# A change to a kernel

A Trainium2 kernel in raw Bass. Each change is traced through the code before it is run; then its result is given, and at the end why.

## The inputs

The reference program's inputs, by name, type and shape:

~~~text
x: float32 [4096, 128]
adj: float32 [4096, 4096]
L0_gnn_W: float32 [128, 256]
L0_gnn_b: float32 [128]
L1_gnn_W: float32 [128, 128]
L1_gnn_b: float32 [128]
L2_gnn_W_msg: float32 [128, 128]
L2_gnn_b_msg: float32 [128]
L2_gnn_W_ih: float32 [384, 128]
L2_gnn_W_hh: float32 [384, 128]
L2_gnn_b_ih: float32 [384]
L2_gnn_b_hh: float32 [384]
L3_gnn_W1: float32 [128, 128]
L3_gnn_b1: float32 [128]
L3_gnn_W2: float32 [128, 128]
L3_gnn_b2: float32 [128]
~~~

## The kernel

This version passes the check below. Parts that the changes do not touch are left out, as marked.

~~~python
import concourse.bass as bass
from concourse import mybir
from contextlib import ExitStack
P = 128
N = 4096
BLK = 512
TPB = BLK // P
NB = N // BLK
NT = N // P
LAYERS = 5
UK = 2
UNITS = N // P // UK
SLOTS = 8
STAGED = 4
TOPK = 4
GSLOTS = 4
(IDENT, W_SELF, W_NEIGH, W_L1, W_MSG, W_IR, W_IZ, W_IN, W_HR, W_HZ, W_HN, W_LAP1, W_LAP2,
 ROW_L1, ROW_LAP1, ROW_LAP2) = range(16)
(C_L0, C_MSG, C_IR, C_IZ, C_IN, C_HR, C_HZ, C_HN) = range(8)
PACK = 16 * P + 8
class Steps:
    def __init__(self, eng, sem):
        self.eng, self.sem, self.base, self.n = eng, sem, 0, 0
    def add(self, ins):
        ins.then_inc(self.sem, 1)
        self.n += 1
    def value(self):
        return self.base + self.n
    def settle(self):
        self.eng.wait_ge(self.sem, self.value())
    def turn(self, base):
        self.base, self.n = base, 0
def behind_units(at_units, steps):
    groups = {}
    for u, step in zip(at_units, steps):
        groups.setdefault(u, []).append(step)
    return {u: lambda group=group: [step() for step in group] for u, group in groups.items()}
def loaded_value(q, u):
    return 16 * (UNITS // SLOTS * q + u // SLOTS + 1)
WHOLE = {1: (3, 7, 11, 15), 2: (3, 7, 11, 15), 3: (3, 7, 11, 15), 4: (7, 15)}
WHOLE_BESIDE_SCANS = (*range(10), 14, 15)
SPLIT_FIRST = (7, 10, 14)
def whole_units(p, b):
    at_start = isinstance(b, int) and b == 0
    if p == 0:
        return [u for u in range(UNITS) if at_start or u not in SPLIT_FIRST]
    return WHOLE_BESIDE_SCANS if p == 4 and at_start else WHOLE[p]
def split_units(p, b):
    return [u for u in range(UNITS) if u not in whole_units(p, b)]
def staged_slot(p, b, u):
    return split_units(p, b).index(u) % STAGED
def split_count(p, b, u):
    ahead = sum(len(split_units(a, c)) for a in range(p) for c in range(NB))
    if not isinstance(b, int) or b > 0:
        ahead = len(split_units(p, 0)) + len(split_units(p, 1)) * (b - 1) + ahead
    return ahead + split_units(p, b).index(u) + 1
def before(p, b):
    return (p, b - 1) if not isinstance(b, int) or b > 0 else (p - 1, NB - 1)
def used_before(p, b, u):
    slot, same = staged_slot(p, b, u), [x for x in split_units(p, b) if x < u]
    if not any(staged_slot(p, b, x) == slot for x in same):
        p, b = before(p, b)
        same = split_units(p, b)
    held = [x for x in same if staged_slot(p, b, x) == slot]
    return UNITS * (NB * p + b) + held[-1] + 1 if held else None
def whole_count(p, u):
    return sum(len(WHOLE[a]) for a in range(1, p)) + WHOLE[p].index(u) + 1
def gnn_stack(nc, x_in, at_in, pack_in, scaled_rows, out):
    fp32, bf16, u32 = mybir.dt.float32, mybir.dt.bfloat16, mybir.dt.uint32
    ALU, ACT = mybir.AluOpType, mybir.ActivationFunctionType
    ctx = ExitStack()
    with ctx:
        def sb(name, shape, dt=fp32):
            return ctx.enter_context(nc.sbuf_tensor(name, shape, dt))
        def sem(name):
            return ctx.enter_context(nc.semaphore(name))
        r32 = mybir.dt.float32r
        place = [(nc.sbuf_base + 31) // 32 * 32]
        def at(name, shape, dt, offset):
            return nc.alloc_sbuf_tensor_at(name, shape, dt, offset=offset)
        def take(name, kib):
            place[0] += kib * 1024
            ctx.enter_context(nc.sbuf_tensor(name, [P, kib * 256], fp32))
            return place[0] - kib * 1024
# ... lines 85 to 92 left out
        X = sb("X", [P, NB, TPB, P])
        G_last = at("G_last", [P, NB, TPB, P], fp32, last_at)
        G_first_hi = at("G_first_hi", [P, len(SPLIT_FIRST), UK, P], r32, last_at)
        G_first_lo = at("G_first_lo", [P, len(SPLIT_FIRST), UK, P], r32, last_at + 8192)
        HT = sb("HT", [P, NB, BLK])
        ring = sb("ring", [P, SLOTS, UK, BLK])
        A_hi = sb("A_hi", [P, STAGED, UK, BLK], r32)
        A_lo = sb("A_lo", [P, STAGED, UK, BLK], r32)
        G_whole = sb("G_whole", [P, 4, UK, P])
        pack = sb("pack", [P, PACK])
        colsum = sb("colsum", [P, TPB, BLK])
        rows_T = sb("rows_T", [P, BLK])
        gate_z = colsum[:, 2, :]
        cand = colsum[:, 3, :]
        nat = sb("nat", [P, TPB, P])
        folded = nat[:, :, :].rearrange("p t f -> p (t f)")
# ... lines 109 to 114 left out
        rstd = sb("rstd", [P, TPB])
        degree = sb("degree", [P, NB, TPB])
        deg_pair = sb("deg_pair", [P, 2, TPB])
        deg_root = sb("deg_root", [P, 2, TPB])
        inv_root = sb("inv_root", [P, NB, 2, TPB])
        ssum = sb("ssum", [P, TPB])
        norm = sb("norm", [P, TPB])
        neg_sq = sb("neg_sq", [P, NT])
        sq_aug = colsum[0:3, :, :].bitcast(bf16).rearrange("p t (b n) -> p (t b) n", n=BLK)
        part_hi = sb("part_hi", [3, BLK], bf16)
        part_mid = sb("part_mid", [3, BLK], bf16)
        rest = sb("rest", [3, BLK])
        mixed = sb("mixed", [3, BLK])
        ones3 = sb("ones3", [3, P], bf16)
        halves = sb("halves", [P, 3])
        ones = sb("ones", [P, 1])
        eps_ln = sb("eps_ln", [P, 1])
        eps_d2 = sb("eps_d2", [P, 1])
        gate_bias = sb("gate_bias", [P, 2])
        best = rows_T[:, 0:NT * 8].rearrange("p (t e) -> p t e", e=8)
        best_at = sb("best_at", [P, NT, 8], u32)
        picks = sb("picks", [P, GSLOTS, TOPK], u32)
        simil = sb("simil", [P, NT, TOPK])
        deg2 = sb("deg2", [P, NT])
        root2 = sb("root2", [P, NT])
        d2inv = sb("d2inv", [P, NT])
        ps = ctx.enter_context(nc.psum_tensor("ps", [P, 8, BLK], fp32))
        TB, GB, AUX = 2, 3, 4
        w = lambda i: pack[:, i * P:(i + 1) * P]
        col = lambda i: pack[:, 16 * P + i:16 * P + i + 1]
        ident = w(IDENT)
        flat = lambda t, b: t[:, b, :, :].rearrange("p t f -> p (t f)")
        pack_loaded, rest_loaded, consts_set = sem("pack_loaded"), sem("rest_loaded"), sem("consts_set")
        x_loaded = [sem(f"x_loaded{b}") for b in range(NB)]
        at_loaded = [sem(f"at_loaded{s}") for s in range(SLOTS)]
        used, summed = sem("used"), sem("summed")
        upper_ready, lower_ready = sem("upper_ready"), sem("lower_ready")
        whole_ready = sem("whole_ready")
        firsthi_ready, firstlo_ready = sem("firsthi_ready"), sem("firstlo_ready")
        rowsT_ready, nat_full = sem("rowsT_ready"), sem("nat_full")
        stats_ready, std_ready, hn_ready = sem("stats_ready"), sem("std_ready"), sem("hn_ready")
        hT_full, hTs_ready, g_full, g_ready = sem("hT_full"), sem("hTs_ready"), sem("g_full"), sem("g_ready")
        ghi_ready = sem("ghi_ready")
        raw_full, raw_ready = sem("raw_full"), sem("raw_ready")
        colsum_ready, degree_full = sem("colsum_ready"), sem("degree_full")
        pair_ready, root_ready, inv_ready = sem("pair_ready"), sem("root_ready"), sem("inv_ready")
        v_ready, ss_ready, ssmax_ready, norm_ready = sem("v_ready"), sem("ss_ready"), sem("ssmax_ready"), sem("norm_ready")
        gates_full, rz_ready, t_ready, n_ready, u_ready = (
            sem("gates_full"), sem("rz_ready"), sem("t_ready"), sem("n_ready"), sem("u_ready"))
        z_ready, zT_full, z2_ready, sqrow_full, aug_ready = (
            sem("z_ready"), sem("zT_full"), sem("z2_ready"), sem("sqrow_full"), sem("aug_ready"))
        ztile_ready, half_full, half_out, scanned = sem("ztile_ready"), sem("half_full"), sem("half_out"), sem("scanned")
        clamp_ready, dist_ready, simil_ready, deg2_ready, root2_ready = (
            sem("clamp_ready"), sem("dist_ready"), sem("simil_ready"), sem("deg2_ready"), sem("root2_ready"))
        last_ready, lasthi_ready, lastlo_ready = sem("last_ready"), sem("lasthi_ready"), sem("lastlo_ready")
        zss_ready, negsq_ready = sem("zss_ready"), sem("negsq_ready")
        d2_ready, scaled_ready = sem("d2_ready"), sem("scaled_ready")
        rows_stored = sem("rows_stored")
        gathered = [sem(f"gathered{s}") for s in range(GSLOTS)]
        picks_ready = sem("picks_ready")
        weighted, x_final, out_stored = sem("weighted"), sem("x_final"), sem("out_stored")
        bias_ready, dve_step = sem("bias_ready"), sem("dve_step")
        SPARES = 8
        spare = sb("spare", [P, 3 * SPARES])
        holds = [0]
        def hold(eng, semaphore, value):
            eng.wait_ge(semaphore, value)
            if isinstance(value, int):
                return
            holds[0] += 1
            at = lambda e: spare[:, e * SPARES + holds[0] % SPARES:e * SPARES + holds[0] % SPARES + 1]
            if eng is nc.vector:
                nc.vector.memset(at(0), 0.0)
            elif eng is nc.scalar:
                nc.scalar.activation(at(1), ones[:, :], ACT.Copy)
            else:
                nc.gpsimd.tensor_tensor(at(2), ones[:, :], ones[:, :], ALU.add)
        pair_bank = lambda c: (c + 4) % 8
        acc_bank = lambda p, b: b % 2 + (4 if p == 4 else 0)
        first_hn, first_hTs = (hn, nat), (hTs, rows_T)
        first_hT, first_G = (TB, AUX), (GB, AUX + 1)
        block = ctx.enter_context(nc.Block())
        @block.sync
        def _(sp):
            def load_x(b):
                sp.dma_start(X[:, b, :, :], x_in[:, b, :, :]).then_inc(x_loaded[b], 16)
            def load_unit(q, u):
                sp.dma_start(ring[:, u % SLOTS, :, :], at_in[q, u, :, :, :]).then_inc(at_loaded[u % SLOTS], 16)
            def load_first(b, u_from=0):
                for u in range(u_from, UNITS):
                    last = UNITS * b + u - SLOTS
                    sp.wait_ge(used, last + 1)
                    sp.wait_ge(summed, last + 1)
                    load_unit(b, u)
            def load_block(p, b):
                for u in range(UNITS):
                    (lp, lb), lu = ((p, b), u - SLOTS) if u >= SLOTS else (before(p, b), u + UNITS - SLOTS)
                    held = UNITS * (NB * lp + lb) + lu + 1
                    if lp == 0:
                        sp.wait_ge(used, held)
                        sp.wait_ge(summed, held)
                    elif lu in whole_units(lp, lb):
                        sp.wait_ge(used, held)
                    else:
                        sp.wait_ge(lower_ready, split_count(lp, lb, lu))
                    load_unit(b, u)
            load_x(0)
            sp.dma_start(pack[:, 0:3 * P], pack_in[:, 0:3 * P]).then_inc(pack_loaded, 16)
            load_x(1)
            for u in range(SLOTS):
                load_unit(0, u)
                if u + 2 < NB:
                    load_x(u + 2)
            sp.dma_start(pack[:, 3 * P:PACK], pack_in[:, 3 * P:PACK]).then_inc(rest_loaded, 16)
            load_first(0, SLOTS)
            with sp.Fori(1, NB) as b:
                load_first(b)
            for p in range(1, LAYERS - 1):
                load_block(p, 0)
                with sp.Fori(1, NB) as b:
                    load_block(p, b)
            def send(b):
                sp.wait_ge(x_final, b + 1)
                sp.dma_start(out[b, :, :, :], X[:, b, :, :]).then_inc(out_stored, 16)
            load_block(4, 0)
            load_block(4, 1)
            with sp.Fori(2, NB) as b:
                load_block(4, b)
                send(b - 2)
            send(NB - 2)
            send(NB - 1)
            sp.wait_ge(out_stored, 16 * NB)
        @block.tensor
        def _(pe):
            mm = nc.tensor.matmul
            def first_block(b, after):
                acc = ps[:, acc_bank(0, b), :]
                if isinstance(b, int):
                    pe.wait_ge(hTs_ready, 1)
                else:
                    pe.wait_ge(rowsT_ready, b - 1)
                mm(acc, w(W_SELF), HT[:, b, :], start=True, stop=False)
                for u in range(UNITS):
                    if isinstance(b, int) and u % 2 == 0:
                        pe.wait_ge(g_ready, u // 2 + 1)
                    if u in split_units(0, b):
                        i, slot = SPLIT_FIRST.index(u), staged_slot(0, b, u)
                        pe.wait_ge(firstlo_ready, len(SPLIT_FIRST))
                        pe.wait_ge(lower_ready, split_count(0, b, u))
                        for k in range(UK):
                            mm(acc, G_first_hi[:, i, k, :], A_hi[:, slot, k, :], start=False, stop=False)
                            mm(acc, G_first_hi[:, i, k, :], A_lo[:, slot, k, :], start=False, stop=False)
                            last = mm(acc, G_first_lo[:, i, k, :], A_hi[:, slot, k, :], start=False, stop=False)
                        last.then_inc(used, 1)
                        if u in after:
                            after[u]()
                        continue
                    pe.wait_ge(at_loaded[u % SLOTS], loaded_value(b, u))
                    for k in range(UK):
                        last = mm(acc, G_first[:, u // 2, u % 2 * UK + k, :], ring[:, u % SLOTS, k, :],
                                  start=False, stop=(u == UNITS - 1 and k == UK - 1))
                    last.then_inc(used, 1)
                    if u in after:
                        after[u]()
            def split_block(p, b, after):
                q = NB * p + b
                odd = 1 if p == 4 else p % 2
                acc = ps[:, acc_bank(p, b), :]
                pe.wait_ge(rowsT_ready, q - 1)
                for u in range(UNITS):
                    m, whole = u // 2, u in whole_units(p, b)
                    if isinstance(b, int):
                        if p == 4 and b == 0:
                            pe.wait_ge(last_ready if whole else lastlo_ready, m + 1)
                        elif p == 4:
                            pe.wait_ge(lastlo_ready, NB)
                        elif whole:
                            pe.wait_ge(whole_ready, whole_count(p, u))
                        else:
                            pe.wait_ge(g_ready, NB * p + m + 1)
                    if whole:
                        pe.wait_ge(at_loaded[u % SLOTS], loaded_value(q, u))
                    else:
                        pe.wait_ge(lower_ready, split_count(p, b, u))
                    for k in range(UK):
                        kk = u % 2 * UK + k
                        begin, end = u == 0 and k == 0, u == UNITS - 1 and k == UK - 1
                        if whole:
                            G = G_last[:, m, kk, :] if p == 4 else G_whole[:, WHOLE[p].index(u), k, :]
                            last = mm(acc, G, ring[:, u % SLOTS, k, :], start=begin, stop=end)
                        else:
                            slot = staged_slot(p, b, u)
                            hi, lo = A_hi[:, slot, k, :], A_lo[:, slot, k, :]
                            mm(acc, G_hi[odd][:, m, kk, :], hi, start=begin, stop=False)
                            mm(acc, G_hi[odd][:, m, kk, :], lo, start=False, stop=False)
                            last = mm(acc, G_lo[odd][:, m, kk, :], hi, start=False, stop=end)
                    last.then_inc(used, 1)
                    if u in after:
                        after[u]()
            def to_natural(p, b):
                q = NB * p + b
                if p == 2:
                    pe.wait_ge(u_ready, b + 1)
                    src = cand
                else:
                    pe.wait_ge(rowsT_ready, q + 1)
                    src = rows_T
                if p == 3 and not (isinstance(b, int) and b == 0):
                    pe.wait_ge(z2_ready, b)
                elif p == 4:
                    if not (isinstance(b, int) and b == 0):
                        pe.wait_ge(x_final, b)
                else:
                    pe.wait_ge(hTs_ready, q + NB)
                for n in range(TPB):
                    last = nc.tensor.transpose(ps[:, TB, n * P:(n + 1) * P], src[:, n * P:(n + 1) * P], ident)
                last.then_inc(nat_full, 1)
            def h_transposes(h):
                pe.wait_ge(hn_ready, h + 1)
                pe.wait_ge(hTs_ready, h)
                for n in range(TPB):
                    last = nc.tensor.transpose(ps[:, TB, n * P:(n + 1) * P], hn[:, n, :], ident)
                last.then_inc(hT_full, 1)
            def first_transposes(b):
                pe.wait_ge(hn_ready, b + 1)
                if b >= 2:
                    pe.wait_ge(hTs_ready, b - 1)
                for n in range(TPB):
                    last = nc.tensor.transpose(ps[:, first_hT[b % 2], n * P:(n + 1) * P],
                                               first_hn[b % 2][:, n, :], ident)
                last.then_inc(hT_full, 1)
            def first_operand(b):
                pe.wait_ge(hTs_ready, b + 1)
                if b >= 2:
                    pe.wait_ge(g_ready, b - 1)
                for n in range(TPB):
                    last = mm(ps[:, first_G[b % 2], n * P:(n + 1) * P],
                              first_hTs[b % 2][:, n * P:(n + 1) * P], w(W_NEIGH), start=True, stop=True)
                last.then_inc(g_full, 1)
            def operand(h, weight, raw=None):
# ... lines 355 to 359 left out
                last.then_inc(g_full, 1)
                if raw is not None:
                    for n in range(TPB):
                        last = mm(ps[:, AUX, n * P:(n + 1) * P], hTs[:, n * P:(n + 1) * P], w(raw),
                                  start=True, stop=True)
                    last.then_inc(raw_full, 1)
            def degree_sums(b):
                pe.wait_ge(colsum_ready, b + 1)
                if not (isinstance(b, int) and b == 0):
                    pe.wait_ge(pair_ready, b)
                for n in range(TPB):
                    last = mm(ps[:, AUX, n:n + 1], folded[:, n * P:(n + 1) * P], ones[:, :],
                              start=True, stop=True)
                last.then_inc(degree_full, 1)
            def gates(b):
                pe.wait_ge(rowsT_ready, 2 * NB + b + 1)
                if isinstance(b, int) and b == 0:
                    pe.wait_ge(pair_ready, NB)
                else:
                    pe.wait_ge(raw_ready, b)
                for n, (wi, wh) in enumerate(((W_IR, W_HR), (W_IZ, W_HZ))):
# ... lines 381 to 384 left out
            def z_transposes(b):
                pe.wait_ge(z_ready, b + 1)
                for n in range(TPB):
                    last = nc.tensor.transpose(ps[:, TB, n * P:(n + 1) * P], nat[:, n, :], ident)
                last.then_inc(zT_full, 1)
            def square_row(b):
                pe.wait_ge(z2_ready, b + 1)
                if isinstance(b, int) and b == 0:
                    pe.wait_ge(g_ready, 4 * NB)
                else:
                    pe.wait_ge(aug_ready, b)
                mm(ps[0:3, GB, :], halves[:, :], hTs[:, :], start=True, stop=True).then_inc(sqrow_full, 1)
            def steps(p, b):
                h = NB * (p + 1) + b
                natural = lambda: to_natural(p, b)
                layernormed = lambda: h_transposes(h)
                return ((lambda: (degree_sums(b), natural()), layernormed, lambda: operand(h, W_L1)),
                        (natural, layernormed, lambda: operand(h, W_MSG)),
                        (lambda: gates(b), natural, layernormed, lambda: operand(h, W_LAP1, W_LAP2)),
                        (natural, lambda: z_transposes(b), lambda: square_row(b)),
                        (natural,))[p]
            def over(at_units, p, b):
                return behind_units(at_units, steps(p, b))
# ... lines 408 to 412 left out
            def next_operand(b):
                if b + 1 < NB:
                    first_transposes(b + 1)
                first_operand(b)
            first_block(0, {2 * b - 2: lambda b=b: next_operand(b) for b in range(1, NB)})
            pe.wait_ge(rest_loaded, 16)
            with pe.Fori(1, NB) as b:
                first_block(b, over(PE_FIRST, 0, b - 1))
            for p in range(1, 4):
                split_block(p, 0, over(PE_TURN[p - 1], p - 1, NB - 1))
                with pe.Fori(1, NB) as b:
                    split_block(p, b, over(PE_AT[p], p, b - 1))
            def pair_columns(c, zt):
                mm(ps[:, pair_bank(c), :], zt, HT[:, c, :], start=True, stop=False)
                return mm(ps[:, pair_bank(c), :], ones3[:, :], sq_aug[:, c, :], start=False, stop=True)
            def pair_rows(t, odd):
                pe.wait_ge(ztile_ready, t)
                for half in range(2):
                    pe.wait_ge(half_out, 2 * t + half - 1)
                    for c in range(4 * half, 4 * half + 4):
                        last = pair_columns(c, (gate_r, hTs)[odd][:, 0:P])
                    last.then_inc(half_full, 1)
            def first_pairs(columns):
                for c in columns:
                    pe.wait_ge(aug_ready, c + 1)
                    last = pair_columns(c, HT[:, 0, 0:P])
                    if c % 4 == 3:
                        last.then_inc(half_full, 1)
# ... lines 441 to 447 left out
            pair_rows(1, 1)
            with pe.Fori(1, NT // 2) as pair:
                t = 2 * pair
                pair_rows(t, 0)
# ... lines 452 to 454 left out
            split_block(4, 1, over(PE_TURN[4], 4, 0))
            with pe.Fori(2, NB) as b:
                split_block(4, b, over(PE_AT[4], 4, b - 1))
            for step in steps(4, NB - 1):
                step()
        @block.scalar
        def _(act):
            def f(out_ap, in_ap, func, **k):
                return nc.scalar.activation(out_ap, in_ap, func, **k)
            def copy_out(p, b):
                q = NB * p + b
                act.wait_ge(used, UNITS * (q + 1))
                if p or not isinstance(b, int):
                    act.wait_ge(nat_full, q)
                if p == 0:
                    ins = f(rows_T[:, :], ps[:, acc_bank(p, b), :], ACT.Relu, bias=col(C_L0))
                elif p == 2:
                    ins = f(rows_T[:, :], ps[:, acc_bank(p, b), :], ACT.Relu, bias=col(C_MSG))
                else:
                    ins = f(rows_T[:, :], ps[:, acc_bank(p, b), :], ACT.Copy)
                ins.then_inc(rowsT_ready, 1)
            def roots(h, odd=0):
                act.wait_ge(stats_ready, h + 1)
                f(std[:, odd, :], meanvar[:, odd, :, 1], ACT.Sqrt, bias=eps_ln[:, :]).then_inc(std_ready, 1)
            def rectify(h, b, p):
                act.wait_ge(hT_full, h + 1)
                if p in (0, 2):
                    f(HT[:, b, :], ps[:, TB, :], ACT.Relu)
                f(hTs[:, :], ps[:, TB, :], ACT.Relu).then_inc(hTs_ready, 1)
            def operand_out(h, b, p):
                act.wait_ge(g_full, h + 1)
                if p == 2:
                    last = f(flat(G_hi[0], b), ps[:, GB, :], ACT.Copy)
                else:
                    hold(act, inv_ready, b + 1)
                    for n in range(TPB):
                        last = f(G_hi[1][:, b, n, :], ps[:, GB, n * P:(n + 1) * P], ACT.Copy,
                                 scale=inv_root[:, b, 1 if p == 1 else 0, n:n + 1])
                last.then_inc(ghi_ready, 1)
                if p == 3:
                    act.wait_ge(raw_full, b + 1)
                    f(flat(G_last, b), ps[:, AUX, :], ACT.Copy).then_inc(raw_ready, 1)
            def degree_roots(b):
                act.wait_ge(pair_ready, b + 1)
                f(deg_root[:, :, :], deg_pair[:, :, :], ACT.Sqrt).then_inc(root_ready, 1)
            def squares(p, b):
                act.wait_ge(v_ready if p == 1 else z_ready, b + 1)
                for n in range(TPB):
                    last = f(gate_r[:, n * P:(n + 1) * P], nat[:, n, :], ACT.Square,
                             accum_out=ssum[:, n:n + 1] if p == 1 else neg_sq[:, bass.ds(b * TPB + n, 1)])
                last.then_inc(ss_ready if p == 1 else zss_ready, 1)
            def norms(b):
                act.wait_ge(ssmax_ready, b + 1)
                f(norm[:, :], ssum[:, :], ACT.Sqrt).then_inc(norm_ready, 1)
            def sigmoids(b):
                act.wait_ge(gates_full, b + 1)
                act.wait_ge(bias_ready, 1)
                f(gate_r[:, :], ps[:, AUX, :], ACT.Sigmoid, bias=gate_bias[:, 0:1])
                f(gate_z, ps[:, AUX + 1, :], ACT.Sigmoid, bias=gate_bias[:, 1:2]).then_inc(rz_ready, 1)
            def candidate(b):
                act.wait_ge(t_ready, b + 1)
                f(hTs[:, :], cand, ACT.Tanh, bias=col(C_IN)).then_inc(n_ready, 1)
            def z_out(b):
                act.wait_ge(zT_full, b + 1)
                f(HT[:, b, :], ps[:, TB, :], ACT.Copy)
                f(hTs[:, :], ps[:, TB, :], ACT.Square).then_inc(z2_ready, 1)
            def scale_neighbours(b, k):
                hold(act, gathered[k], 16 * TOPK * (b + 1))
                for r in range(TOPK):
                    last = f(landing[:, k, r, :], landing[:, k, r, :], ACT.Copy,
                             scale=simil[:, bass.ds(TPB * b + k, 1), r])
                last.then_inc(scaled_ready, 1)
            def steps(p, b):
                h = NB * (p + 1) + b
                tail = (lambda: roots(h), lambda: rectify(h, b, p + 1), lambda: operand_out(h, b, p + 1))
                out_of = lambda: copy_out(p, b)
                return ((out_of, lambda: degree_roots(b), *tail),
                        (out_of, lambda: squares(1, b), lambda: norms(b), *tail),
                        (out_of, lambda: sigmoids(b), lambda: candidate(b), *tail),
                        (out_of, lambda: squares(3, b), lambda: z_out(b)),
                        (out_of, *(lambda k=k: scale_neighbours(b, k) for k in range(TPB))))[p]
            def over(at_units, p, b):
                return behind_units(at_units, steps(p, b))
            def upper_block(p, b, after):
                for u in range(UNITS):
                    if u in split_units(p, b):
                        act.wait_ge(at_loaded[u % SLOTS], loaded_value(NB * p + b, u))
                        if used_before(p, b, u) is not None:
                            act.wait_ge(used, used_before(p, b, u))
                        f(A_hi[:, staged_slot(p, b, u), :, :], ring[:, u % SLOTS, :, :],
                          ACT.Copy).then_inc(upper_ready, 1)
                    if u in after:
                        after[u]()
            def first_rectify(b):
                act.wait_ge(hT_full, b + 1)
                if b >= 2:
                    act.wait_ge(g_full, b - 1)
                f(HT[:, b, :], ps[:, first_hT[b % 2], :], ACT.Relu)
                f(first_hTs[b % 2][:, :], ps[:, first_hT[b % 2], :], ACT.Relu).then_inc(hTs_ready, 1)
            def first_operand_out(b):
                act.wait_ge(g_full, b + 1)
                f(flat(G_first, b), ps[:, first_G[b % 2], :], ACT.Copy).then_inc(g_ready, 1)
# ... lines 557 to 564 left out
            act.wait_ge(g_ready, NB)
            for i, u in enumerate(SPLIT_FIRST):
                f(G_first_hi[:, i, :, :], G_first[:, u // 2, u % 2 * UK:u % 2 * UK + UK, :],
                  ACT.Copy).then_inc(firsthi_ready, 1)
            act.wait_ge(rest_loaded, 16)
            with act.Fori(1, NB) as b:
                upper_block(0, b, over(ACT_FIRST, 0, b - 1))
            for p in range(1, 4):
                upper_block(p, 0, over(ACT_TURN[p - 1], p - 1, NB - 1))
                with act.Fori(1, NB) as b:
                    upper_block(p, b, over(ACT_AT[p], p, b - 1))
            out_of, row_squares, z_copies = steps(3, NB - 1)
# ... lines 577 to 579 left out
            def stage_tile(t, odd):
                if not (isinstance(t, int) and t <= 2):
                    act.wait_ge(half_full, 2 * t - 2)
                f((gate_r, hTs)[odd][:, 0:P], HT[:, :, :].rearrange("p b (t n) -> p (b t) n", n=P)[:, t, :],
                  ACT.Copy).then_inc(ztile_ready, 1)
            def pair_out(t, odd):
                if not (isinstance(t, int) and t < 2):
                    act.wait_ge(scanned, t - 1)
                for half in range(2):
                    hold(act, half_full, 2 * t + half + 1)
                    bank = pair_bank(4 * half)
                    f(scores[odd][:, half * (N // 2):(half + 1) * (N // 2)],
                      ps[:, bank:bank + 4, :].rearrange("p c n -> p (c n)"), ACT.Identity,
                      scale=2.0, bias=neg_sq[:, bass.ds(t, 1)]).then_inc(half_out, 1)
            def similarity(b):
                rows = simil[:, bass.ds(TPB * b, TPB), :]
                hold(act, clamp_ready, b + 1)
                f(rows, rows, ACT.Sqrt, scale=-1.0, bias=eps_d2[:, :]).then_inc(dist_ready, 1)
                hold(act, dist_ready, b + 1)
                f(rows, rows, ACT.Exp, scale=-0.5).then_inc(simil_ready, 1)
            def new_roots(b):
                rows = bass.ds(TPB * b, TPB)
                hold(act, deg2_ready, b + 1)
                f(root2[:, rows], deg2[:, rows], ACT.Sqrt).then_inc(root2_ready, 1)
            def scale_last(b):
                hold(act, d2_ready, b + 1)
                for n in range(TPB):
                    last = f(G_last[:, b, n, :], G_last[:, b, n, :], ACT.Copy,
                             scale=d2inv[:, bass.ds(TPB * b + n, 1)])
                last.then_inc(last_ready, 1)
                hold(act, last_ready, b + 1)
                f(flat(G_hi[1], b), flat(G_last, b), ACT.Copy).then_inc(lasthi_ready, 1)
            def tiles_out(b):
                behind = (similarity, new_roots, scale_last, None)
                for k in range(TPB):
                    t = TPB * b + k
                    pair_out(t, k % 2)
                    if not isinstance(t, int) or t + 2 < NT:
                        stage_tile(t + 2, k % 2)
                    if behind[k] and not (isinstance(b, int) and b == 0):
                        behind[k](b - 1)
            act.wait_ge(sqrow_full, NB)
# ... lines 622 to 624 left out
            tiles_out(0)
            with act.Fori(1, NB - 1) as b:
                tiles_out(b)
            last = NB - 1
# ... lines 629 to 638 left out
            upper_block(4, 1, over(ACT_TURN[4], 4, 0))
            with act.Fori(2, NB) as b:
                upper_block(4, b, over(ACT_AT[4], 4, b - 1))
            for step in steps(4, NB - 1):
                step()
        @block.vector
        def _(dve):
            v = nc.vector
            own = Steps(dve, dve_step)
            def rows_of(t, b):
                return flat(t, b)
            def statistics(h, b, odd=0):
                for n in range(TPB):
                    last = v.bn_stats(stats[:, odd, n, :], X[:, b, n, :])
                own.add(last)
                hold(dve, dve_step, own.value())
                for n in range(TPB):
                    last = v.bn_aggr(meanvar[:, odd, n, :], stats[:, odd, n, :])
                last.then_inc(stats_ready, 1)
            def normalise(h, b, odd=0, rows=hn, ahead=1):
                dve.wait_ge(std_ready, h + 1)
                own.add(v.reciprocal(rstd[:, :], std[:, odd, :]))
                own.settle()
                if not isinstance(h, int) or h >= ahead:
                    dve.wait_ge(hT_full, h + 1 - ahead)
                for n in range(TPB):
                    last = v.tensor_scalar(rows[:, n, :], X[:, b, n, :], meanvar[:, odd, n, 0:1],
                                           rstd[:, n:n + 1], ALU.subtract, ALU.mult)
                last.then_inc(hn_ready, 1)
            def operand_rest(b, p):
                odd = p % 2
                dve.wait_ge(ghi_ready, NB * (p - 1) + b + 1)
                if p == 2:
                    last = v.tensor_tensor(flat(G_lo[odd], b), ps[:, GB, :], flat(G_hi[odd], b).bitcast(fp32),
                                           ALU.subtract)
                else:
                    for n in range(TPB):
                        last = v.scalar_tensor_tensor(
                            G_lo[odd][:, b, n, :], ps[:, GB, n * P:(n + 1) * P],
                            inv_root[:, b, 1 if p == 1 else 0, n:n + 1],
                            G_hi[odd][:, b, n, :].bitcast(fp32), ALU.mult, ALU.subtract)
                last.then_inc(g_ready, 1)
            def sum_pieces(b, after):
                if not (isinstance(b, int) and b == 0):
                    dve.wait_ge(colsum_ready, b)
                for u in range(UNITS):
                    dve.wait_ge(at_loaded[u % SLOTS], loaded_value(b, u))
                    half = colsum[:, u % 2 * UK:u % 2 * UK + UK, :]
                    if u < 2:
                        ins = v.tensor_copy(half, ring[:, u % SLOTS, :, :])
                    else:
                        dve.wait_ge(summed, UNITS * b + u - 1)
                        ins = v.tensor_tensor(half, half, ring[:, u % SLOTS, :, :], ALU.add)
                    ins.then_inc(summed, 1)
                    if u in split_units(0, b):
                        lower(0, b, u)
                    if u in after:
                        after[u]()
                dve.wait_ge(summed, UNITS * (b + 1))
                own.add(v.tensor_tensor(colsum[:, 0:2, :], colsum[:, 0:2, :], colsum[:, 2:4, :], ALU.add))
                own.settle()
                if isinstance(b, int) and b == 0:
                    dve.wait_ge(hT_full, NB)
                else:
                    dve.wait_ge(degree_full, b)
                v.tensor_tensor(folded, colsum[:, 0, :], colsum[:, 1, :], ALU.add).then_inc(colsum_ready, 1)
            def degrees(b):
                dve.wait_ge(degree_full, b + 1)
                if not (isinstance(b, int) and b == 0):
                    dve.wait_ge(root_ready, b)
                v.tensor_copy(degree[:, b, :], ps[:, AUX, 0:TPB])
                v.tensor_copy(deg_pair[:, 0, :], ps[:, AUX, 0:TPB])
                v.tensor_scalar(deg_pair[:, 1, :], ps[:, AUX, 0:TPB], 1.0, None, ALU.add).then_inc(pair_ready, 1)
            def inverse_roots(b):
                dve.wait_ge(root_ready, b + 1)
                v.reciprocal(inv_root[:, b, :, :], deg_root[:, :, :]).then_inc(inv_ready, 1)
            def add_rows(p, b):
                dve.wait_ge(nat_full, NB * p + b + 1)
                own.add(v.tensor_tensor(rows_of(X, b), rows_of(X, b), ps[:, TB, :], ALU.add))
                hold(dve, dve_step, own.value())
            def l1_rows(b):
                q = NB + b
                dve.wait_ge(nat_full, q + 1)
                sums = nat[:, :, :].rearrange("p t f -> p (t f)")
                own.add(v.tensor_tensor(sums, rows_of(G_lo[1], b).bitcast(fp32), ps[:, TB, :], ALU.add))
                own.settle()
                own.add(v.tensor_tensor(sums, sums, rows_of(G_hi[1], b).bitcast(fp32), ALU.add))
                own.settle()
                for n in range(TPB):
                    last = v.scalar_tensor_tensor(nat[:, n, :], nat[:, n, :], inv_root[:, b, 1, n:n + 1],
                                                  w(ROW_L1), ALU.mult, ALU.add)
                last.then_inc(v_ready, 1)
            def square_floor(b):
                dve.wait_ge(ss_ready, b + 1)
                v.tensor_scalar(ssum[:, :], ssum[:, :], 1e-24, None, ALU.max).then_inc(ssmax_ready, 1)
            def add_unit_rows(b):
                dve.wait_ge(norm_ready, b + 1)
                own.add(v.reciprocal(rstd[:, :], norm[:, :]))
                own.settle()
                for n in range(TPB):
                    last = v.scalar_tensor_tensor(X[:, b, n, :], nat[:, n, :], rstd[:, n:n + 1], X[:, b, n, :],
                                                  ALU.mult, ALU.add)
                own.add(last)
                hold(dve, dve_step, own.value())
            def reset(b):
                dve.wait_ge(rz_ready, b + 1)
                own.add(v.scalar_tensor_tensor(cand, ps[:, AUX + 3, :], col(C_HN), gate_r[:, :],
                                               ALU.add, ALU.mult))
                own.settle()
                v.tensor_tensor(cand, cand, ps[:, AUX + 2, :], ALU.add).then_inc(t_ready, 1)
            def update(b):
                dve.wait_ge(n_ready, b + 1)
                own.add(v.tensor_tensor(cand, HT[:, b, :], hTs[:, :], ALU.subtract))
                own.settle()
                own.add(v.tensor_tensor(cand, cand, gate_z, ALU.mult))
                own.settle()
                v.tensor_tensor(cand, cand, hTs[:, :], ALU.add).then_inc(u_ready, 1)
# ... lines 756 to 795 left out
            def over(at_units, p, b):
                return behind_units(at_units, steps(p, b))
            def lower(p, b, u):
                slot = staged_slot(p, b, u)
                dve.wait_ge(upper_ready, split_count(p, b, u))
                v.tensor_tensor(A_lo[:, slot, :, :], ring[:, u % SLOTS, :, :],
                                A_hi[:, slot, :, :].bitcast(fp32), ALU.subtract).then_inc(lower_ready, 1)
            def lower_block(p, b, after):
                for u in range(UNITS):
                    if u in split_units(p, b):
                        lower(p, b, u)
                    if u in after:
                        after[u]()
            def whole_rows(p, j):
                u = WHOLE[p][j]
                m, kk = u // 2, u % 2 * UK
                dve.wait_ge(used, UNITS * NB * p)
                dve.wait_ge(g_ready, NB * p + m + 1)
                v.tensor_tensor(G_whole[:, j, :, :], G_hi[p % 2][:, m, kk:kk + UK, :].bitcast(fp32),
                                G_lo[p % 2][:, m, kk:kk + UK, :].bitcast(fp32), ALU.add).then_inc(whole_ready, 1)
            def with_whole_rows(p, after):
                both = dict(after)
                for j, u in enumerate(WHOLE_AT[p]):
                    first = after.get(u, lambda: None)
                    both[u] = lambda j=j, first=first: (first(), whole_rows(p, j))
                return both
            def counted(loop, bodies, expected, first=1):
                start = own.value()
                with loop as b:
                    own.turn(start + (b - first) * expected)
                    bodies(b)
                    assert own.n == expected, own.n
                return start
            def first_rows(b):
                if b + 1 < NB:
                    dve.wait_ge(x_loaded[b + 1], 16)
                    statistics(b + 1, b + 1, (b + 1) % 2)
                normalise(b, b, b % 2, first_hn[b % 2], 2)
# ... lines 834 to 839 left out
            sum_pieces(0, {2 * b - 4: lambda b=b: first_rows(b) for b in range(2, NB)})
            for i, u in enumerate(SPLIT_FIRST):
                dve.wait_ge(firsthi_ready, i + 1)
                v.tensor_tensor(G_first_lo[:, i, :, :], G_first[:, u // 2, u % 2 * UK:u % 2 * UK + UK, :],
                                G_first_hi[:, i, :, :].bitcast(fp32), ALU.subtract).then_inc(firstlo_ready, 1)
            dve.wait_ge(rest_loaded, 16)
            v.tensor_tensor(gate_bias[:, :], pack[:, 16 * P + C_IR:16 * P + C_IR + 2],
                            pack[:, 16 * P + C_HR:16 * P + C_HR + 2], ALU.add).then_inc(bias_ready, 1)
            start = counted(dve.Fori(1, NB), lambda b: sum_pieces(b, over(DVE_FIRST, 0, b - 1)), DVE_STEPS[0])
            own.turn(start + (NB - 1) * DVE_STEPS[0])
            for p in range(1, 4):
                lower_block(p, 0, with_whole_rows(p, over(DVE_TURN[p - 1], p - 1, NB - 1)))
                start = counted(dve.Fori(1, NB),
                                lambda b: lower_block(p, b, over(DVE_AT[p], p, b - 1)), DVE_STEPS[p])
                own.turn(start + (NB - 1) * DVE_STEPS[p])
            for step in steps(3, NB - 1):
                step()
            def scan(t):
                dve.wait_ge(half_out, 2 * t + 2)
                row = scores[t % 2][:, :]
                own.add(v.max(best[:, t, :], row))
                own.settle()
                v.max_index(best_at[:, t, :], best[:, t, :], row).then_inc(scanned, 1)
            def clamp(b):
                own.settle()
                v.tensor_scalar(simil[:, TPB * b:TPB * (b + 1), :], best[:, TPB * b:TPB * (b + 1), 0:TOPK],
                                0.0, None, ALU.min).then_inc(clamp_ready, 1)
            def new_degrees(b):
                rows = slice(TPB * b, TPB * (b + 1))
                dve.wait_ge(simil_ready, b + 1)
                own.add(v.reduce_sum(deg2[:, rows], simil[:, rows, :], axis=mybir.AxisListType.X))
                own.settle()
                v.tensor_tensor(deg2[:, rows], deg2[:, rows], degree[:, b, :], ALU.add).then_inc(deg2_ready, 1)
            def new_inverse(b):
                rows = slice(TPB * b, TPB * (b + 1))
                dve.wait_ge(root2_ready, b + 1)
                v.reciprocal(d2inv[:, rows], root2[:, rows]).then_inc(d2_ready, 1)
            def last_rest(b):
                dve.wait_ge(lasthi_ready, b + 1)
                v.tensor_tensor(flat(G_lo[1], b), flat(G_last, b), flat(G_hi[1], b).bitcast(fp32),
                                ALU.subtract).then_inc(lastlo_ready, 1)
# ... lines 881 to 887 left out
            def weigh(b, k):
                dve.wait_ge(scaled_ready, TPB * b + k + 1)
                slot = landing[:, k, :, :]
                own.add(v.tensor_tensor(slot[:, 0:2, :], slot[:, 0:2, :], slot[:, 2:4, :], ALU.add))
                own.settle()
                v.tensor_tensor(near[:, k, :], slot[:, 0, :], slot[:, 1, :], ALU.add).then_inc(weighted, 1)
            def last_rows(b):
                dve.wait_ge(weighted, TPB * b + TPB)
                dve.wait_ge(nat_full, 4 * NB + b + 1)
                own.add(v.tensor_tensor(nat[:, :, :].rearrange("p t f -> p (t f)"), near[:, :, :].rearrange("p t f -> p (t f)"),
                                        ps[:, TB, :], ALU.add))
                own.settle()
                for n in range(TPB):
                    last = v.scalar_tensor_tensor(nat[:, n, :], nat[:, n, :],
                                                  d2inv[:, bass.ds(b * TPB + n, 1)],
                                                  w(ROW_LAP2), ALU.mult, ALU.add)
                own.add(last)
                own.settle()
                v.tensor_tensor(rows_of(X, b), rows_of(X, b), nat[:, :, :].rearrange("p t f -> p (t f)"),
                                ALU.add).then_inc(x_final, 1)
            lower_block(4, 0, {0: lambda: (scan(NT - 2), last_rest(NB - 2)),
                               9: lambda: (scan(NT - 1), clamp(NB - 1)),
                               11: lambda: new_degrees(NB - 1), 13: lambda: new_inverse(NB - 1),
                               14: lambda: last_rest(NB - 1)})
            lower_block(4, 1, over(DVE_TURN[4], 4, 0))
            start = counted(dve.Fori(2, NB),
                            lambda b: lower_block(4, b, over(DVE_AT[4], 4, b - 1)), DVE_STEPS[4], 2)
            own.turn(start + (NB - 2) * DVE_STEPS[4])
            for step in steps(4, NB - 1):
                step()
        @block.gpsimd
        def _(pool):
            g = nc.gpsimd
            g.memset(ones3[:, :], 1.0)
            g.memset(halves[:, :], -0.5)
            g.memset(ones[:, :], 1.0)
            g.memset(eps_ln[:, :], 1e-5)
            g.memset(eps_d2[:, :], 1e-10).then_inc(consts_set, 1)
            for b in range(NB):
                pool.wait_ge(last_ready, b + 1)
                pool.dma_start(scaled_rows.rearrange("(b t p) f -> b p t f", t=TPB, p=P)[b],
                               G_last[:, b, :, :]).then_inc(rows_stored, 16)
            pool.wait_ge(rows_stored, 16 * NB)
            pool.wait_ge(scanned, NT)
            def gather(t, k):
                if not (isinstance(t, int) and t < GSLOTS):
                    pool.wait_ge(weighted, t - GSLOTS + 1)
                g.tensor_copy(picks[:, k, :], best_at[:, t, 0:TOPK]).then_inc(picks_ready, 1)
                hold(pool, picks_ready, t + 1)
                for r in range(TOPK):
                    pool.indirect_dma_start(
                        out=landing[:, k, r, :], out_offset=None, in_=scaled_rows,
                        in_offset=bass.IndirectOffsetOnAxis(ap=picks[:, k, r:r + 1], axis=0),
                    ).then_inc(gathered[k], 16)
            for k in range(GSLOTS):
                gather(k, k)
            with pool.Fori(1, NT // GSLOTS) as turn:
                for k in range(GSLOTS):
                    gather(GSLOTS * turn + k, k)
PE_FIRST, ACT_FIRST, DVE_FIRST = (0, 7, 10), (0, 1, 7, 10, 13), (5, 7, 9, 15)
PE_AT = {1: (0, 10, 11), 2: (0, 6, 10, 11), 3: (0, 6, 9), 4: (2,)}
ACT_AT = {1: (4, 7, 8, 10, 13, 15), 2: (0, 5, 6, 11, 13, 14), 3: (2, 6, 10), 4: (2, 3, 7, 8, 11)}
DVE_AT = {1: (4, 6, 8, 11, 15), 2: (5, 7, 9, 11, 14), 3: (3, 14), 4: (3, 6, 8, 11, 14)}
PE_TURN = {0: (0, 9, 10), 1: (0, 10, 11), 2: (0, 5, 10, 11), 4: (3,)}
ACT_TURN = {0: (1, 7, 10, 12, 13), 1: (4, 7, 8, 11, 13, 15), 2: (0, 5, 6, 11, 13, 14), 4: (2, 9, 12, 15, 15)}
DVE_TURN = {0: (3, 6, 9, 13), 1: (4, 5, 8, 11, 15), 2: (5, 6, 8, 11, 14), 4: (10, 13, 15, 15, 15)}
WHOLE_AT = {1: (2, 3, 10, 15), 2: (2, 4, 11, 15), 3: (1, 4, 11, 15)}
DVE_STEPS = (4, 6, 6, 7, 6)
def kernel(**inputs):
    import numpy as np
    import concourse.bacc as bacc
    from concourse.bass_utils import run_bass_kernel_spmd
    fp32 = mybir.dt.float32
    get = lambda n: np.asarray(inputs[n])
    x = np.ascontiguousarray(get("x").reshape(NB, TPB, P, P).transpose(2, 0, 1, 3))
    at = np.ascontiguousarray(get("adj").reshape(NB, BLK, UNITS, UK, P).transpose(0, 2, 4, 3, 1))
    w0, w1, wm = get("L0_gnn_W"), get("L1_gnn_W"), get("L2_gnn_W_msg")
    wi, wh = get("L2_gnn_W_ih"), get("L2_gnn_W_hh")
    bi, bh = get("L2_gnn_b_ih").reshape(3, P), get("L2_gnn_b_hh").reshape(3, P)
    mats = [np.eye(P, dtype=np.float32), w0[:, :P].T, w0[:, P:].T, w1.T, wm.T]
    mats += [wi[g * P:(g + 1) * P].T for g in range(3)] + [wh[g * P:(g + 1) * P].T for g in range(3)]
    mats += [get("L3_gnn_W1"), get("L3_gnn_W2")]
    mats += [np.broadcast_to(get(n), (P, P)) for n in ("L1_gnn_b", "L3_gnn_b1", "L3_gnn_b2")]
    cols = [get("L0_gnn_b"), get("L2_gnn_b_msg"), bi[0], bi[1], bi[2], bh[0], bh[1], bh[2]]
    pack = np.ascontiguousarray(np.concatenate(mats + [c.reshape(P, 1) for c in cols], axis=1))
    nc = bacc.Bacc("TRN2", target_bir_lowering=False, num_devices=1, dynamic_dma_scratch_size=8192)
    arrays = {"x_rows": x, "adj_t": at, "packed": pack}
    aps = [nc.dram_tensor(n, a.shape, fp32, kind="ExternalInput").ap() for n, a in arrays.items()]
    scaled_rows = nc.dram_tensor("scaled_rows", (N, P), fp32, kind="Internal").ap()
    out = nc.dram_tensor("out_rows", (NB, P, TPB, P), fp32, kind="ExternalOutput").ap()
    gnn_stack(nc, *aps, scaled_rows, out)
    r = run_bass_kernel_spmd(nc, [arrays], core_ids=[0])
    got = r.results[0]["out_rows"]
    return np.ascontiguousarray(got.transpose(0, 2, 1, 3)).reshape(N, P)
~~~

## The check

Each version is built for the chip and then run in the instruction-level simulator with its race detector on. The run must end, and the outputs must be finite and agree with the reference within bounds. A version can fail by a data race, a semaphore race, a deadlock, NaN or inf, wrong values, a read of memory that it has not written, or a refusal by the build. The simulator fills memory that was never written with NaN and refuses most reads of bytes that still belong to an earlier tile.

## Change 1, to the kernel above

~~~diff
--- before.py
+++ after.py
@@ -39,7 +39,7 @@
     return 16 * (UNITS // SLOTS * q + u // SLOTS + 1)
 WHOLE = {1: (3, 7, 11, 15), 2: (3, 7, 11, 15), 3: (3, 7, 11, 15), 4: (7, 15)}
 WHOLE_BESIDE_SCANS = (*range(10), 14, 15)
-SPLIT_FIRST = (7, 10, 14)
+SPLIT_FIRST = (1, 3, 5, 7, 9, 11, 13)
 def whole_units(p, b):
     at_start = isinstance(b, int) and b == 0
     if p == 0:
@@ -147,7 +147,7 @@
         pack_loaded, rest_loaded, consts_set = sem("pack_loaded"), sem("rest_loaded"), sem("consts_set")
         x_loaded = [sem(f"x_loaded{b}") for b in range(NB)]
         at_loaded = [sem(f"at_loaded{s}") for s in range(SLOTS)]
-        used, summed = sem("used"), sem("summed")
+        used, even_summed, odd_summed = sem("used"), sem("even_summed"), sem("odd_summed")
         upper_ready, lower_ready = sem("upper_ready"), sem("lower_ready")
         whole_ready = sem("whole_ready")
         firsthi_ready, firstlo_ready = sem("firsthi_ready"), sem("firstlo_ready")
@@ -204,7 +204,7 @@
                 for u in range(u_from, UNITS):
                     last = UNITS * b + u - SLOTS
                     sp.wait_ge(used, last + 1)
-                    sp.wait_ge(summed, last + 1)
+                    sp.wait_ge(odd_summed if u % 2 else even_summed, last + 1)
                     load_unit(b, u)
             def load_block(p, b):
                 for u in range(UNITS):
@@ -212,7 +212,7 @@
                     held = UNITS * (NB * lp + lb) + lu + 1
                     if lp == 0:
                         sp.wait_ge(used, held)
-                        sp.wait_ge(summed, held)
+                        sp.wait_ge(odd_summed if lu % 2 else even_summed, held)
                     elif lu in whole_units(lp, lb):
                         sp.wait_ge(used, held)
                     else:
@@ -682,19 +682,21 @@
                 if not (isinstance(b, int) and b == 0):
                     dve.wait_ge(colsum_ready, b)
                 for u in range(UNITS):
-                    dve.wait_ge(at_loaded[u % SLOTS], loaded_value(b, u))
-                    half = colsum[:, u % 2 * UK:u % 2 * UK + UK, :]
-                    if u < 2:
-                        ins = v.tensor_copy(half, ring[:, u % SLOTS, :, :])
-                    else:
-                        dve.wait_ge(summed, UNITS * b + u - 1)
-                        ins = v.tensor_tensor(half, half, ring[:, u % SLOTS, :, :], ALU.add)
-                    ins.then_inc(summed, 1)
+                    half = colsum[:, 0:UK, :]
+                    if u % 2 == 0:
+                        dve.wait_ge(at_loaded[u % SLOTS], loaded_value(b, u))
+                        if u == 0:
+                            ins = v.tensor_copy(half, ring[:, u % SLOTS, :, :])
+                        else:
+                            dve.wait_ge(even_summed, UNITS * b + u)
+                            ins = v.tensor_tensor(half, half, ring[:, u % SLOTS, :, :], ALU.add)
+                        ins.then_inc(even_summed, 2)
                     if u in split_units(0, b):
                         lower(0, b, u)
                     if u in after:
                         after[u]()
-                dve.wait_ge(summed, UNITS * (b + 1))
+                dve.wait_ge(even_summed, UNITS * (b + 1))
+                dve.wait_ge(odd_summed, UNITS * (b + 1))
                 own.add(v.tensor_tensor(colsum[:, 0:2, :], colsum[:, 0:2, :], colsum[:, 2:4, :], ALU.add))
                 own.settle()
                 if isinstance(b, int) and b == 0:
@@ -923,6 +925,20 @@
             g.memset(ones[:, :], 1.0)
             g.memset(eps_ln[:, :], 1e-5)
             g.memset(eps_d2[:, :], 1e-10).then_inc(consts_set, 1)
+            def sum_odd_pieces(b):
+                half = colsum[:, UK:2 * UK, :]
+                pool.wait_ge(at_loaded[1], loaded_value(b, 1))
+                pool.wait_ge(at_loaded[3], loaded_value(b, 3))
+                if not (isinstance(b, int) and b == 0):
+                    pool.wait_ge(colsum_ready, b)
+                g.tensor_tensor(half, ring[:, 1, :, :], ring[:, 3, :, :], ALU.add).then_inc(odd_summed, 4)
+                for u in range(5, UNITS, 2):
+                    pool.wait_ge(at_loaded[u % SLOTS], loaded_value(b, u))
+                    pool.wait_ge(odd_summed, UNITS * b + u - 1)
+                    g.tensor_tensor(half, half, ring[:, u % SLOTS, :, :], ALU.add).then_inc(odd_summed, 2)
+            sum_odd_pieces(0)
+            with pool.Fori(1, NB) as b:
+                sum_odd_pieces(b)
             for b in range(NB):
                 pool.wait_ge(last_ready, b + 1)
                 pool.dma_start(scaled_rows.rearrange("(b t p) f -> b p t f", t=TPB, p=P)[b],
~~~

### Trace

1. The hunks, in order.
   - `SPLIT_FIRST` grows from three units to (1, 3, 5, 7, 9, 11, 13). It touches `G_first_hi`, `G_first_lo`, the slots of `A_hi` and `A_lo`, and the `upper_ready`, `lower_ready`, `firsthi_ready` and `firstlo_ready` counts.
   - `summed` is replaced by `even_summed` and `odd_summed`.
   - `load_first` and `load_block` wait on the semaphore of the unit's parity.
   - `sum_pieces` sums only even units, into `colsum[:, 0:2]`, with increments of 2. The closing add waits for both counts.
   - The Pool engine gains `sum_odd_pieces`, which reads odd ring slots and writes `colsum[:, 2:4]` with increments of 4 and then 2.
   - `ACT_FIRST`, `DVE_FIRST` and `PE_FIRST` do not change.

2. Space of the overlay. `G_first_hi` holds 7 * 2 * 128 * 4 = 7168 bytes per partition at `last_at`. `G_first_lo` holds the same from `last_at + 8192`, so it ends at 15360. `G_last` is 8 * 4 * 128 * 4 = 16384 bytes. Both fit without overlap.

3. Do the sum counts agree with the loader? `even_summed` stands at 16b + u + 2 after even u. The chain wait `UNITS * b + u` is met exactly by the add of u - 2. `odd_summed` goes 4, 6, 8, ... 16 in a block. For u = 5 the Pool waits for 16b + 4, and for u = 15 it waits for 16b + 14. The loader wants last + 1: for block 0, u = 9 that is 2, met by the first Pool add at 4. For u = 13 it is 6, met by the add of unit 5. In block 7 the closing waits want 128, and both semaphores get 8 * 16. The counts close.

4. Are the increments and operands legal? The Trainium skill's overview lists compute semaphores as incrementing by 1, and here they go by 2 and 4. Whether the builder refuses that cannot be settled from it, so a small doubt stays. The Pool operands `ring` and `colsum` are both in SBUF, fp32, [128, 2, 512], which is legal for `tensor_tensor`.

5. Can the Pool overwrite `colsum[:, 2:4]` while Vector reads it? For b = 1 the Pool waits for `colsum_ready` at 1, an increment on the `folded` add. Before that add stands `own.settle()`, which waits for the add that reads `colsum[:, 2:4]`. The write comes after the read. Pool-to-Pool reuse of `half` is covered by the `odd_summed` wait before each add.

6. Is an odd ring slot safe for `lower`, now that Vector no longer waits on `at_loaded` there? `lower` waits for `upper_ready`, raised by a Scalar copy issued after `act.wait_ge(at_loaded...)`. The reload waits for `used`, and the matmul behind `used` waited for `lower_ready`. The order holds.

7. Staging slots. The indices give 1→0, 3→1, 5→2, 7→3, 9→0, 11→1, 13→2. For u = 1, `used_before` finds no earlier user in the block and takes unit 9 of the block before: 16(b-1) + 10. For u = 9 it takes unit 1: 16b + 2. `split_count(0, b, u)` is 7(b-1) + index + 1, which is 1 for b = 1, u = 1 and 49 for b = 7, u = 13. Layer 1 starts from 49. These close.

8. Does the new placement of split units fit the steps that hang behind units? Take b = 1, the first loop trip. Scalar runs `upper_block(0, b, over(ACT_FIRST, 0, b - 1))` with `ACT_FIRST` = (0, 1, 7, 10, 13) and steps `(out_of, lambda: degree_roots(b), *tail)`. After u = 0 comes `copy_out(0, 0)`. At u = 1 it does the `A_hi` copy, raising `upper_ready` to 1, and then `after[1]` is `degree_roots(0)`, which does `act.wait_ge(pair_ready, b + 1)`, that is `pair_ready` >= 1. Only past that wait does Scalar reach u = 3.

9. Who raises `pair_ready`? In the printed code only `degrees(b)` does. It is a layer 0 step of Vector; the Vector `steps` is left out. However, `over(DVE_FIRST, 0, b - 1)` puts every such step at unit 5, 7, 9 or 15, the earliest after u = 5. It cannot have run for block 0 before the loop either: `degrees(0)` waits for `degree_full` >= 1, which Tensor raises in `degree_sums(0)`, placed by `PE_FIRST` = (0, 7, 10) behind unit 0 of `first_block(1)`. Vector's straight-line code before the loop would have to wait for that, and the closing part of `sum_pieces` does not call `degrees`.

10. What does Vector do before `after[5]` in trip b = 1? At u = 0 and 2 it adds even pieces. At u = 1 it runs `lower(0, 1, 1)`, waiting for `upper_ready` >= 1, which is met. At u = 3 it runs `lower(0, 1, 3)`, and `dve.wait_ge(upper_ready, split_count(p, b, u))` asks for 2. The second increment is Scalar's copy of unit 3, behind `degree_roots(0)`. Both streams are in order, so the circle is: Scalar at u = 1 waits for `pair_ready` 1. Vector at u = 3 waits for `upper_ready` 2, before it can reach `degrees(0)` at u = 5 or later.

11. Can another engine break the circle? Tensor gets past unit 1 with `lower_ready` 1 and unit 2, then stops at unit 3 for `lower_ready` 2, which Vector owes. Tensor raises neither `pair_ready` nor `upper_ready`. The Pool sums odd pieces and raises only `odd_summed`. The loader stalls once `used` stops. With the old (7, 10, 14), Vector reached `after[5]` before any `lower`, and Scalar had no copy before unit 7, so that circle did not exist.

12. Weighing. The parity counts, the Pool accumulation, the overlay and the staging slots hold. The increment size is a minor open doubt about the build. The circle between `degree_roots(0)` and `lower(0, 1, 3)` depends on no timing and is met in the first loop trip on every schedule. The version is expected to hang there.

Verdict before the run: it deadlocks (chance of passing: 3 in 100).

### Result

The version deadlocked.

~~~text
DeadlockException: Deadlock detected!
simulate(): machine quiescent with 27 timeline(s) still parked — deadlock:
  core 0 I-1266: parked on SemWait { wait: SyncWait { sync_type: semaphore, id: 123, ant_name: Some("lower_ready"), wait_mode: sem_ge_reg, wait_value: None, wait_reg: Some("PE_tmp_1263") }, receive_overhead_ns: 29 }
  core 0 I-213: parked on SemWait { wait: SyncWait { sync_type: semaphore, id: 119, ant_name: Some("used"), wait_mode: sem_ge_reg, wait_value: None, wait_reg: Some("SP_tmp_210") }, receive_overhead_ns: 0 }
  core 0 I-2923: parked on SemWait { wait: SyncWait { sync_type: semaphore, id: 141, ant_name: Some("pair_ready"), wait_mode: sem_ge_reg, wait_value: None, wait_reg: Some("Activation_Activation___fori_2889_i_snap_2892") }, receive_overhead_ns: 8 }
[cut]
~~~

## Trying a fix

Steps 8 to 11 found this circle. Activation I-2923 on `pair_ready` is `degree_roots` behind unit 1; I-1266 on `lower_ready`, register PE_tmp_1263, is Tensor; I-213 on `used` is the loader. Vector's line is cut. `ACT_FIRST` must place `degree_roots` later.

~~~diff
--- before.py
+++ after.py
@@ -961,5 +961,5 @@
                 for k in range(GSLOTS):
                     gather(GSLOTS * turn + k, k)
-PE_FIRST, ACT_FIRST, DVE_FIRST = (0, 7, 10), (0, 1, 7, 10, 13), (5, 7, 9, 15)
+PE_FIRST, ACT_FIRST, DVE_FIRST = (0, 7, 10), (0, 7, 7, 10, 13), (5, 7, 9, 15)
 PE_AT = {1: (0, 10, 11), 2: (0, 6, 10, 11), 3: (0, 6, 9), 4: (2,)}
 ACT_AT = {1: (4, 7, 8, 10, 13, 15), 2: (0, 5, 6, 11, 13, 14), 3: (2, 6, 10), 4: (2, 3, 7, 8, 11)}
~~~

Scalar now copies units 1, 3, 5 and 7 into four different slots before `degree_roots`, so Vector can reach its steps behind units 5 and 7. The copy of unit 9 needs only `used` of unit 1, so the later steps should close too. `roots` still follows `degree_roots`. The grouping of Vector's left-out `steps` and what else lies at `last_at` remain small doubts; no count or space total changes. Chance of passing: 85 in 100.

The patched version passed the check.

The pass bears out the cause: with `degree_roots` behind unit 7 the circle is gone. The patched version was not run on a chip. It cures the fault and keeps every line of the change; it gives up the early start of `degree_roots`, now beside `roots`. In the forecast, "needs only `used` of unit 1" is false: the copy also waits on `act.wait_ge(at_loaded[u % SLOTS], ...)`.

## Why change 1 failed

The deciding rule comes from the code: each engine meets its waits in written order, and two of them wait on each other. The old `SPLIT_FIRST` (7, 10, 14) protected the placement in `ACT_FIRST`: no split unit came before Vector's unit 5. A chip would hang too; the Trainium skill's page on debugging hangs names unsatisfiable semaphore waits as a cause.

The trace in hindsight. The verdict was right, and steps 8 to 10 decided it. Step 5 is wrong that an `odd_summed` wait stands before each Pool add: the first add of a block has none, and from block 1 on `colsum_ready` orders it. In step 10 the piece of unit 0 is copied by `v.tensor_copy`, not added. Neither slip bears on the verdict. Step 9 leans on the left-out Vector `steps`, which it says, and closes the gap with the `DVE_FIRST` units and the `degree_full` dependence. The doubt of step 4 is settled for the build and the simulator: the patched version keeps the increments of 2 and 4. What a chip does with them is not run.

To carry over. When a change makes more units need a cross-engine handoff, walk both in-order streams through the first loop trip, and check that no step hung behind a unit waits on a step which the other engine reaches only after a handoff that itself comes after that wait.
